# Separate weight buffers for the conditional long-list pass of the MoE layer

A Trainium2 kernel in Tile, reviewed for correctness before it was run.

## The reference

~~~python
import numpy as np
import jax
import jax.numpy as jnp
def _softmax(x, axis=-1):
    return jax.nn.softmax(x, axis=axis)
def _gelu(x):
    return jax.nn.gelu(x, approximate=True)
def _silu(x):
    return jax.nn.silu(x)
def _sigmoid(x):
    return jax.nn.sigmoid(x)
def _layernorm(x, axis=-1, eps=1e-05):
    m = jnp.mean(x, axis=axis, keepdims=True)
    v = jnp.var(x, axis=axis, keepdims=True)
    return (x - m) / jnp.sqrt(v + eps)
def _scatter_add(tgt, idx, src, axis=0):
    return tgt.at[idx].add(src)
def _segment_sum(src, seg, n):
    return jax.ops.segment_sum(src, seg, n)
kernel_name = 'mk_perceiver_d1_seqx_r2_348fa1'
def setup_inputs(seed: int=0):
    np.random.seed(seed)
    _w = jnp.asarray
    def _rec_inputs():
        import jax
        import jax.numpy as jnp
        _rk = jax.random.key(seed)
        x = -0.0003929 + 0.9999 * jax.random.normal(jax.random.fold_in(_rk, 1), (32, 32, 512), jnp.float32)
        _lenS = 32 - jax.random.randint(jax.random.fold_in(_rk, 7), (32,), 0, max(1, 32 // 4) + 1, jnp.int32)
        _lenS2 = 257 - jax.random.randint(jax.random.fold_in(_rk, 8), (32,), 0, max(1, 257 // 4) + 1, jnp.int32)
        _ctx_768P = jax.random.normal(jax.random.fold_in(_rk, 11), (32, 16, 384), jnp.float32)
        _ctx_768c = jax.random.dirichlet(jax.random.fold_in(_rk, 511), 0.3 * jnp.ones((16,), jnp.float32), (32, 257))
        _ctx_768t = jnp.einsum('bsk,bkd->bsd', _ctx_768c, _ctx_768P)
        _ctx_768t = _ctx_768t * jax.lax.rsqrt(jnp.mean(jnp.square(_ctx_768t)) + 1e-12) * 0.953939
        ctx_768 = -7.36909e-05 + 0.999899 * (_ctx_768t + 0.3 * jax.random.normal(jax.random.fold_in(_rk, 611), (32, 257, 384), jnp.float32))
        return (x, ctx_768)
    x, ctx_768 = _rec_inputs()
    def _L0_xattn_setup():
        import jax, jax.numpy as jnp
        import numpy as np
        EPS = 1e-05
        def layernorm(x, g, b):
            mu = jnp.mean(x, axis=-1, keepdims=True)
            var = jnp.mean(jnp.square(x - mu), axis=-1, keepdims=True)
            return (x - mu) * jax.lax.rsqrt(var + EPS) * g + b
        key = jax.random.key(seed)
        ks = jax.random.split(key, 12)
        B, L1, L2 = (8, 1024, 1024)
        D1, D2, E = (512, 384, 512)
        s1, s2, se = (D1 ** (-0.5), D2 ** (-0.5), E ** (-0.5))
        return {'modality1': jax.random.normal(ks[0], (B, L1, D1), jnp.float32), 'modality2': jax.random.normal(ks[1], (B, L2, D2), jnp.float32), 'ln1_g': jnp.ones((D1,), jnp.float32), 'ln1_b': jnp.zeros((D1,), jnp.float32), 'ln2_g': jnp.ones((D2,), jnp.float32), 'ln2_b': jnp.zeros((D2,), jnp.float32), 'Wq': jax.random.normal(ks[2], (D1, E), jnp.float32) * s1, 'bq': jax.random.normal(ks[3], (E,), jnp.float32) * 0.01, 'Wk': jax.random.normal(ks[4], (D2, E), jnp.float32) * s2, 'bk': jax.random.normal(ks[5], (E,), jnp.float32) * 0.01, 'Wv': jax.random.normal(ks[6], (D2, E), jnp.float32) * s2, 'bv': jax.random.normal(ks[7], (E,), jnp.float32) * 0.01, 'Wo': jax.random.normal(ks[8], (E, D1), jnp.float32) * se, 'bo': jax.random.normal(ks[9], (D1,), jnp.float32) * 0.01}
    _L0_xattn_all = _L0_xattn_setup()
    _L0_xattn_in = {k: v for k, v in _L0_xattn_all.items() if k in ('ln1_g', 'ln1_b', 'ln2_g', 'ln2_b', 'Wq', 'bq', 'Wk', 'bk', 'Wv', 'bv', 'Wo', 'bo')}
    del _L0_xattn_all
    def _L0_attn_setup():
        import jax, jax.numpy as jnp
        import numpy as np
        EMBED_DIM = 512
        NUM_HEADS = 16
        HEAD_DIM = EMBED_DIM // NUM_HEADS
        def apply_rope(x):
            B, T, H, D = x.shape
            half = D // 2
            theta = 10000.0 ** (-jnp.arange(half, dtype=x.dtype) / half)
            freqs = jnp.arange(T, dtype=x.dtype)[:, None] * theta[None, :]
            cos = freqs.reshape(1, T, 1, half)
            sin = jnp.sin(freqs).reshape(1, T, 1, half)
            cos = jnp.cos(freqs).reshape(1, T, 1, half)
            x1, x2 = (x[..., :half], x[..., half:])
            return jnp.concatenate([x1 * cos - x2 * sin, x1 * sin + x2 * cos], axis=-1)
        key = jax.random.key(seed)
        ks = jax.random.split(key, 9)
        s = 1.0 / np.sqrt(EMBED_DIM)
        inp = {'x': jax.random.normal(ks[0], (4, 1024, EMBED_DIM), dtype=jnp.float32), 'Wq': jax.random.uniform(ks[1], (EMBED_DIM, EMBED_DIM), jnp.float32, -s, s), 'bq': jnp.zeros((EMBED_DIM,), jnp.float32), 'Wk': jax.random.uniform(ks[2], (EMBED_DIM, EMBED_DIM), jnp.float32, -s, s), 'bk': jnp.zeros((EMBED_DIM,), jnp.float32), 'Wv': jax.random.uniform(ks[3], (EMBED_DIM, EMBED_DIM), jnp.float32, -s, s), 'bv': jnp.zeros((EMBED_DIM,), jnp.float32), 'Wo': jax.random.uniform(ks[4], (EMBED_DIM, EMBED_DIM), jnp.float32, -s, s), 'bo': jnp.zeros((EMBED_DIM,), jnp.float32)}
        return inp
    _L0_attn_all = _L0_attn_setup()
    _L0_attn_in = {k: v for k, v in _L0_attn_all.items() if k in ('Wq', 'bq', 'Wk', 'bk', 'Wv', 'bv', 'Wo', 'bo')}
    del _L0_attn_all
    def _L0_ffn_setup():
        import jax, jax.numpy as jnp
        import numpy as np
        DIM = 512
        NUM_EXPERTS = 8
        ACTIVE_EXPERTS = 2
        EXPERT_DIM = 1024
        key = jax.random.key(seed)
        k1, k2, k3, k4 = jax.random.split(key, 4)
        x = jax.random.normal(k1, (1, 1024, DIM), dtype=jnp.float32)
        gate_w = jax.random.normal(k2, (NUM_EXPERTS, DIM), dtype=jnp.float32) * 0.02
        balance_bias = jnp.zeros((NUM_EXPERTS,), dtype=jnp.float32)
        w1 = jax.random.normal(k3, (NUM_EXPERTS, EXPERT_DIM, DIM), dtype=jnp.float32) * 0.02
        w2 = jax.random.normal(k4, (NUM_EXPERTS, DIM, EXPERT_DIM), dtype=jnp.float32) * 0.02
        return {'x': x, 'gate_w': gate_w, 'balance_bias': balance_bias, 'w1': w1, 'w2': w2}
    _L0_ffn_all = _L0_ffn_setup()
    _L0_ffn_in = {k: v for k, v in _L0_ffn_all.items() if k in ('gate_w', 'balance_bias', 'w1', 'w2')}
    del _L0_ffn_all
    return {'x': x, 'ctx_768': ctx_768, 'L0_xattn_ln1_g': _L0_xattn_in['ln1_g'], 'L0_xattn_ln1_b': _L0_xattn_in['ln1_b'], 'L0_xattn_ln2_g': _L0_xattn_in['ln2_g'], 'L0_xattn_ln2_b': _L0_xattn_in['ln2_b'], 'L0_xattn_Wq': _L0_xattn_in['Wq'], 'L0_xattn_bq': _L0_xattn_in['bq'], 'L0_xattn_Wk': _L0_xattn_in['Wk'], 'L0_xattn_bk': _L0_xattn_in['bk'], 'L0_xattn_Wv': _L0_xattn_in['Wv'], 'L0_xattn_bv': _L0_xattn_in['bv'], 'L0_xattn_Wo': _L0_xattn_in['Wo'], 'L0_xattn_bo': _L0_xattn_in['bo'], 'L0_attn_Wq': _L0_attn_in['Wq'], 'L0_attn_bq': _L0_attn_in['bq'], 'L0_attn_Wk': _L0_attn_in['Wk'], 'L0_attn_bk': _L0_attn_in['bk'], 'L0_attn_Wv': _L0_attn_in['Wv'], 'L0_attn_bv': _L0_attn_in['bv'], 'L0_attn_Wo': _L0_attn_in['Wo'], 'L0_attn_bo': _L0_attn_in['bo'], 'L0_ffn_gate_w': _L0_ffn_in['gate_w'], 'L0_ffn_balance_bias': _L0_ffn_in['balance_bias'], 'L0_ffn_w1': _L0_ffn_in['w1'], 'L0_ffn_w2': _L0_ffn_in['w2']}
def reference(x, ctx_768, L0_xattn_ln1_g, L0_xattn_ln1_b, L0_xattn_ln2_g, L0_xattn_ln2_b, L0_xattn_Wq, L0_xattn_bq, L0_xattn_Wk, L0_xattn_bk, L0_xattn_Wv, L0_xattn_bv, L0_xattn_Wo, L0_xattn_bo, L0_attn_Wq, L0_attn_bq, L0_attn_Wk, L0_attn_bk, L0_attn_Wv, L0_attn_bv, L0_attn_Wo, L0_attn_bo, L0_ffn_gate_w, L0_ffn_balance_bias, L0_ffn_w1, L0_ffn_w2):
    import jax
    import jax.numpy as jnp
    def _L0_xattn_ref(modality1, modality2, ln1_g, ln1_b, ln2_g, ln2_b, Wq, bq, Wk, bk, Wv, bv, Wo, bo):
        import jax, jax.numpy as jnp
        import numpy as np
        EPS = 1e-05
        def layernorm(x, g, b):
            mu = jnp.mean(x, axis=-1, keepdims=True)
            var = jnp.mean(jnp.square(x - mu), axis=-1, keepdims=True)
            return (x - mu) * jax.lax.rsqrt(var + EPS) * g + b
        E = Wq.shape[1]
        scaling = E ** (-0.5)
        x1 = layernorm(modality1, ln1_g, ln1_b)
        x2 = layernorm(modality2, ln2_g, ln2_b)
        q = x1 @ Wq + bq
        k = x2 @ Wk + bk
        v = x2 @ Wv + bv
        scores = jnp.einsum('bqe,bke->bqk', q, k) * scaling
        attn = jax.nn.softmax(scores, axis=-1)
        ctx = jnp.einsum('bqk,bke->bqe', attn, v)
        return ctx @ Wo + bo
    def _L0_attn_ref(x, Wq, bq, Wk, bk, Wv, bv, Wo, bo):
        import jax, jax.numpy as jnp
        import numpy as np
        EMBED_DIM = 512
        NUM_HEADS = 16
        HEAD_DIM = EMBED_DIM // NUM_HEADS
        def apply_rope(x):
            B, T, H, D = x.shape
            half = D // 2
            theta = 10000.0 ** (-jnp.arange(half, dtype=x.dtype) / half)
            freqs = jnp.arange(T, dtype=x.dtype)[:, None] * theta[None, :]
            cos = freqs.reshape(1, T, 1, half)
            sin = jnp.sin(freqs).reshape(1, T, 1, half)
            cos = jnp.cos(freqs).reshape(1, T, 1, half)
            x1, x2 = (x[..., :half], x[..., half:])
            return jnp.concatenate([x1 * cos - x2 * sin, x1 * sin + x2 * cos], axis=-1)
        B, T, C = x.shape
        H, D = (NUM_HEADS, HEAD_DIM)
        q = (x @ Wq.T + bq).reshape(B, T, H, D)
        k = (x @ Wk.T + bk).reshape(B, T, H, D)
        v = (x @ Wv.T + bv).reshape(B, T, H, D)
        q = apply_rope(q)
        k = apply_rope(k)
        scores = jnp.einsum('bthd,bshd->bhts', q, k) / np.sqrt(D).astype(x.dtype)
        attn = jax.nn.softmax(scores, axis=-1)
        out = jnp.einsum('bhts,bshd->bthd', attn, v).reshape(B, T, C)
        return out @ Wo.T + bo
    def _L0_ffn_ref(x, gate_w, balance_bias, w1, w2):
        import jax, jax.numpy as jnp
        import numpy as np
        DIM = 512
        NUM_EXPERTS = 8
        ACTIVE_EXPERTS = 2
        EXPERT_DIM = 1024
        B, S, D = x.shape
        T = B * S
        xf = x.reshape(T, D)
        gate_logits = jnp.einsum('td,ed->te', xf, gate_w)
        gate_scores = jax.nn.sigmoid(gate_logits + balance_bias)
        topk_scores, topk_idx = jax.lax.top_k(gate_scores, ACTIVE_EXPERTS)
        topk_scores = topk_scores / (topk_scores.sum(axis=-1, keepdims=True) + 1e-06)
        comb = jnp.zeros((T, NUM_EXPERTS), dtype=x.dtype)
        comb = comb.at[jnp.arange(T)[:, None], topk_idx].add(topk_scores)
        h = jax.nn.silu(jnp.einsum('td,ehd->teh', xf, w1))
        expert_out = jnp.einsum('teh,edh->ted', h, w2)
        out = jnp.einsum('te,ted->td', comb, expert_out)
        return out.reshape(B, S, D)
    x = x + _L0_xattn_ref(_layernorm(x, axis=-1), ctx_768, L0_xattn_ln1_g, L0_xattn_ln1_b, L0_xattn_ln2_g, L0_xattn_ln2_b, L0_xattn_Wq, L0_xattn_bq, L0_xattn_Wk, L0_xattn_bk, L0_xattn_Wv, L0_xattn_bv, L0_xattn_Wo, L0_xattn_bo)
    x = x + _L0_attn_ref(_layernorm(x, axis=-1), L0_attn_Wq, L0_attn_bq, L0_attn_Wk, L0_attn_bk, L0_attn_Wv, L0_attn_bv, L0_attn_Wo, L0_attn_bo)
    x = x + _L0_ffn_ref(_layernorm(x, axis=-1), L0_ffn_gate_w, L0_ffn_balance_bias, L0_ffn_w1, L0_ffn_w2)
    return x
_drawn_inputs = setup_inputs
def setup_inputs(seed=0):
    import zlib
    import numpy as np
    out = dict(_drawn_inputs(seed))
    spreads = {'L0_xattn_ln1_g': (1.0, 0.2),
     'L0_xattn_ln1_b': (0.0, 0.376),
     'L0_xattn_ln2_g': (1.0, 0.2),
     'L0_xattn_ln2_b': (0.0, 0.1),
     'L0_attn_bq': (0.0, 0.8),
     'L0_attn_bk': (0.0, 0.8),
     'L0_attn_bv': (0.0, 0.1),
     'L0_attn_bo': (0.0, 0.1),
     'L0_ffn_balance_bias': (0.0, 0.1)}
    factors = {'L0_xattn_bq': 27.769,
     'L0_xattn_bk': 64.0,
     'L0_xattn_bv': 5.362,
     'L0_xattn_bo': 4.322,
     'L0_attn_Wq': 3.067,
     'L0_attn_Wk': 2.801}
    for name, (base, spread) in spreads.items():
        noise = np.random.default_rng([zlib.crc32(name.encode()), seed]).standard_normal(out[name].shape)
        drawn = base * np.exp(spread * noise) if base else spread * noise
        out[name] = jnp.asarray(drawn.astype(out[name].dtype))
    for name, factor in factors.items():
        out[name] = (out[name] * factor).astype(out[name].dtype)
    return out
~~~

## The kernel before

This version deadlocked:

~~~text
DeadlockException: Deadlock detected!
Tile w1_4068 (needed by I-4067, BassTileConditionalBlock from kernel.py::643) is waiting for a slot of tag 'ew' of pool 'experts' (bufs=3); only 2 of that tag's slots are held (by w1_505, w2_508), but this control-flow block can't start until as many are free as its body uses.
If the tiles on a line above must be live at the same time, raise bufs= for their tag or give some of them another tag.
  line 702, in kernel: with tile.TileContext(nc) as tc:
~~~

~~~python
from contextlib import ExitStack
import concourse.bass as bass
import concourse.tile as tile
from concourse import mybir
from concourse.bass import ts
from concourse.masks import make_identity
from concourse._compat import with_exitstack
F32 = mybir.dt.float32
I32 = mybir.dt.int32
U32 = mybir.dt.uint32
AF = mybir.ActivationFunctionType
ALU = mybir.AluOpType
AX = mybir.AxisListType
PSUM = bass.MemoryType.PSUM
P = 128
EPS = 1e-5
T = 32
S = 257
NK = 256
D = 512
DC = 384
KD = D // P
KC = DC // P
HD = 32
NH = D // HD
NTT = 8
NE = 8
FF = 1024
KF = FF // P
LIST = NTT * P
CAP = 384
YI, YC, YW = D, D + 4, D + 16
XSCALE = D ** -0.5
ASCALE = HD ** -0.5
G1, B1, G2, B2, BQ, BK, BV, NCOL = 0, 4, 8, 11, 14, 18, 22, 26
RBO, RAQ, RAK, RAV, RAO, RBB, NROW = 0, 512, 1024, 1536, 2048, 2560, 2568
CCOS, CSIN, CTRI, NCON = 0, 32, 64, 128
@with_exitstack
def tile_perceiver_layer(
    ctx: ExitStack,
    tc: tile.TileContext,
    x: bass.AP,
    ctx_768: bass.AP,
    cols: bass.AP,
    rows: bass.AP,
    consts: bass.AP,
    xWq: bass.AP,
    xWkT: bass.AP,
    xWv: bass.AP,
    xWo: bass.AP,
    aWqT: bass.AP,
    aWkT: bass.AP,
    aWvT: bass.AP,
    aWoT: bass.AP,
    gateT: bass.AP,
    w1T: bass.AP,
    w2T: bass.AP,
    out: bass.AP,
):
    nc = tc.nc
    cpool = ctx.enter_context(tc.tile_pool(name="const", bufs=1))
    xpool = ctx.enter_context(tc.tile_pool(name="xres", bufs=1))
    spool = ctx.enter_context(tc.tile_pool(name="small", bufs=4))
    ewp = ctx.enter_context(tc.tile_pool(name="experts", bufs=3))
    ps = ctx.enter_context(tc.tile_pool(name="ps", bufs=4, space=PSUM))
    x_sb = xpool.tile([P, NTT, D], F32, name="x_sb")
    for t in range(NTT):
        nc.sync.dma_start(x_sb[:, t, :], x[ts(t, P), :])
    col = cpool.tile([P, NCOL], F32, name="col")
    nc.sync.dma_start(col, cols)
    con = cpool.tile([P, NCON], F32, name="con")
    nc.sync.dma_start(con, consts)
    gw = cpool.tile([P, KD, NE], F32, name="gw")
    nc.sync.dma_start(gw, gateT.rearrange("(k p) e -> p k e", p=P))
    ident = cpool.tile([P, P], F32, name="ident")
    make_identity(nc, ident)
    mhalf = cpool.tile([P, 16], F32, name="mhalf")
    nc.gpsimd.memset(mhalf, -0.5)
    def evac_scale_bias(i, o, src, scale, bias):
        if i % 2 == 0:
            nc.scalar.activation(o, src, AF.Identity, bias=bias, scale=scale)
        else:
            nc.vector.tensor_scalar(o, src, scale, bias, ALU.mult, ALU.add)
    def evac(i, o, src):
        if i % 2 == 0:
            nc.scalar.copy(o, src)
        else:
            nc.vector.tensor_copy(o, src)
    def rstd_of(mv, n):
        ve = spool.tile([P, n], F32, tag="ve", name="ve")
        nc.vector.tensor_scalar_add(ve, mv[:, :, 1], EPS)
        rs = spool.tile([P, n], F32, tag="rs", name="rs")
        nc.gpsimd.tensor_tensor(rs, ve, mhalf[:, :n], ALU.pow)
        return rs
    def stats_of(src, mv):
        st = spool.tile([P, nc.vector.BN_STATS_DIM], F32, tag="st", name="st")
        nc.vector.bn_stats(st, src)
        nc.vector.bn_aggr(mv, st)
    def normalize(o, src):
        mv = spool.tile([P, 1, 2], F32, tag="mv1", name="mv")
        stats_of(src, mv[:, 0, :])
        rs = rstd_of(mv, 1)
        nc.vector.tensor_scalar(
            o, src, mv[:, 0, 0:1], rs, ALU.subtract, ALU.mult
        )
    def load_expert(dst, src):
        for k in range(2):
            n = src.shape[0] // 2
            nc.gpsimd.dma_start(
                dst.rearrange("p (h r) -> p h r", h=2)[:, k, :].rearrange(
                    "p (k f) -> p k f", f=src.shape[1]
                ),
                src[ts(k, n), :].rearrange("(k p) f -> p k f", p=P),
            )
    def expert_weights(e):
        w1 = ewp.tile([P, KD * FF], F32, tag="ew", name="w1")
        load_expert(w1, w1T[e])
        w2 = ewp.tile([P, KF * D], F32, tag="ew", name="w2")
        load_expert(w2, w2T[e])
        return (
            w1.rearrange("p (k f) -> p k f", f=FF),
            w2.rearrange("p (k f) -> p k f", f=D),
        )
    with ExitStack() as attn:
        wp = attn.enter_context(tc.tile_pool(name="weights", bufs=4))
        rp = attn.enter_context(tc.tile_pool(name="rows", bufs=1))
        def load_weight(src, name):
            k, n = src.shape[0] // P, src.shape[1]
            w = wp.tile([P, KD, D], F32, tag="w", name=name)
            wv = w.rearrange("p k d -> p (k d)")[:, : k * n].rearrange(
                "p (k n) -> p k n", n=n
            )
            nc.scalar.dma_start(wv, src.rearrange("(k p) n -> p k n", p=P))
            return wv
        wq = load_weight(xWq, "wq")
        wkT = load_weight(xWkT, "wkT")
        wv = load_weight(xWv, "wv")
        wo = load_weight(xWo, "wo")
        row = rp.tile([P, NROW], F32, name="row")
        nc.scalar.dma_start(row, rows.broadcast_to([P, NROW]))
        with ExitStack() as xa:
            fm = xa.enter_context(tc.tile_pool(name="fm", bufs=2))
            qp = xa.enter_context(tc.tile_pool(name="qp", bufs=1))
            cx = xa.enter_context(tc.tile_pool(name="cx", bufs=2))
            wk = xa.enter_context(tc.tile_pool(name="xwork", bufs=2))
            ps2 = xa.enter_context(tc.tile_pool(name="psx", bufs=4, space=PSUM))
            q2T = qp.tile([P, KC, NTT * P], F32, name="q2T")
            qb = qp.tile([P, NTT], F32, name="qb")
            def load_ctx(g):
                n = cx.tile([P, 4, 2, DC], F32, tag="n", name="n")
                for b in range(4):
                    nc.sync.dma_start(
                        n[:, b],
                        ctx_768[4 * g + b, 0:NK, :].rearrange(
                            "(p c) d -> p c d", c=2
                        ),
                    )
                nl = cx.tile([P, DC], F32, tag="nl", name="nl")
                for b in range(4):
                    nc.sync.dma_start(
                        nl[ts(b, T), :],
                        ctx_768[4 * g + b, NK : NK + 1, :].broadcast_to([T, DC]),
                    )
                return n, nl
            loaded = {0: load_ctx(0), 1: load_ctx(1)}
            for h in range(2):
                x1T = fm.tile([P, KD, 4 * P], F32, tag="fm", name="x1T")
                for i in range(4):
                    t = 4 * h + i
                    y = wk.tile([P, D], F32, tag="y", bufs=3, name="y")
                    normalize(y, x_sb[:, t, :])
                    y2 = wk.tile([P, D], F32, tag="y", bufs=3, name="y2")
                    normalize(y2, y)
                    pt = ps2.tile([P, KD, P], F32, tag="pt", name="pt")
                    for k in range(KD):
                        nc.tensor.transpose(pt[:, k, :], y2[:, ts(k, P)], ident)
                    for k in range(KD):
                        evac_scale_bias(
                            k,
                            x1T[:, k, ts(i, P)],
                            pt[:, k, :],
                            col[:, G1 + k : G1 + k + 1],
                            col[:, B1 + k : B1 + k + 1],
                        )
                qT = fm.tile([P, KD, 4 * P], F32, tag="fm", name="qT")
                for e in range(KD):
                    pq = ps.tile([P, D], F32, tag="ps", name="pq")
                    for k in range(KD):
                        nc.tensor.matmul(
                            pq, wq[:, k, ts(e, P)], x1T[:, k, :],
                            start=(k == 0), stop=(k == KD - 1),
                        )
                    nc.scalar.activation(
                        qT[:, e, :], pq, AF.Identity,
                        bias=col[:, BQ + e : BQ + e + 1],
                    )
                for c in range(KC):
                    pq = ps.tile([P, D], F32, tag="ps", name="pq2")
                    for e in range(KD):
                        nc.tensor.matmul(
                            pq, wkT[:, e, ts(c, P)], qT[:, e, :],
                            start=(e == 0), stop=(e == KD - 1),
                        )
                    evac(c, q2T[:, c, ts(h, 4 * P)], pq)
                pb = ps.tile([P, D], F32, tag="ps", name="pb")
                for i in range(4):
                    for e in range(KD):
                        nc.tensor.matmul(
                            pb[:, i : i + 1],
                            qT[:, e, ts(i, P)],
                            col[:, BK + e : BK + e + 1],
                            start=(e == 0), stop=(e == KD - 1),
                        )
                nc.vector.tensor_copy(qb[:, ts(h, 4)], pb[:, 0:4])
            aq = load_weight(aWqT, "aq")
            ak = load_weight(aWkT, "ak")
            experts = {0: expert_weights(0)}
            for h in range(2):
                cT = fm.tile([P, KD, 4 * P], F32, tag="fm", name="cT")
                for i in range(4):
                    g = 4 * h + i
                    n, nl = loaded.pop(g)
                    mv = spool.tile([P, 9, 2], F32, tag="mv9", name="mv9")
                    for r in range(8):
                        stats_of(n[:, r // 2, r % 2, :], mv[:, r, :])
                    stats_of(nl, mv[:, 8, :])
                    rs = rstd_of(mv, 9)
                    for r in range(9):
                        v = n[:, r // 2, r % 2, :] if r < 8 else nl
                        nc.vector.tensor_scalar(
                            v, v, mv[:, r, 0:1], rs[:, r : r + 1],
                            ALU.subtract, ALU.mult,
                        )
                    x2T = cx.tile([P, KC, 4, S], F32, tag="x2T", name="x2T")
                    for c in range(KC):
                        sc = col[:, G2 + c : G2 + c + 1]
                        bi = col[:, B2 + c : B2 + c + 1]
                        for bp in range(2):
                            pt = ps2.tile([P, 2, 2, P], F32, tag="pt", name="pt")
                            for j in range(4):
                                nc.tensor.transpose(
                                    pt[:, j // 2, j % 2, :],
                                    n[:, 2 * bp + j // 2, j % 2, ts(c, P)],
                                    ident,
                                )
                            evac_scale_bias(
                                c + bp,
                                x2T[:, c, 2 * bp : 2 * bp + 2, 0:NK],
                                pt.rearrange("p b c k -> p b (c k)"),
                                sc, bi,
                            )
                    pt = ps2.tile([P, 4, P], F32, tag="pt", name="ptl")
                    for c in range(KC):
                        nc.tensor.transpose(pt[:, c, :], nl[:, ts(c, P)], ident)
                    for c in range(KC):
                        nc.vector.tensor_scalar(
                            x2T[:, c, :, NK : NK + 1],
                            pt[:, c, :].rearrange("p (b q) -> p b q", q=T)[:, :, 0:1],
                            col[:, G2 + c : G2 + c + 1],
                            col[:, B2 + c : B2 + c + 1],
                            ALU.mult, ALU.add,
                        )
                    pscore = ps.tile([P, D], F32, tag="ps", name="pscore")
                    for c in range(KC):
                        for b in range(4):
                            nc.tensor.matmul(
                                pscore[ts(b, T), 0:S],
                                q2T[:, c, g * P + b * T : g * P + (b + 1) * T],
                                x2T[:, c, b, :],
                                start=(c == 0), stop=(c == KC - 1),
                            )
                    sc = wk.tile([P, S], F32, tag="sc", name="sc")
                    nc.vector.tensor_scalar_add(sc, pscore[:, 0:S], qb[:, g : g + 1])
                    mx = spool.tile([P, 1], F32, tag="mx", name="mx")
                    nc.vector.reduce_max(mx, sc, axis=AX.X)
                    nm = spool.tile([P, 1], F32, tag="nm", name="nm")
                    nc.vector.tensor_scalar_mul(nm, mx, -XSCALE)
                    ex = wk.tile([P, S], F32, tag="ex", name="ex")
                    sm = spool.tile([P, 1], F32, tag="sm", name="sm")
                    nc.scalar.activation(
                        ex, sc, AF.Exp, bias=nm, scale=XSCALE, accum_out=sm
                    )
                    rc = spool.tile([P, 1], F32, tag="rc", name="rc")
                    nc.vector.reciprocal(rc, sm)
                    el = spool.tile([P, 1], F32, tag="el", name="el")
                    nc.vector.tensor_mul(el, ex[:, NK : NK + 1], rc)
                    pt = ps2.tile([P, 4, P], F32, tag="pt", name="pte")
                    for c in range(2):
                        nc.tensor.transpose(pt[:, c, :], ex[:, ts(c, P)], ident)
                    eT = wk.tile([P, 2, P], F32, tag="eT", name="eT")
                    nc.scalar.copy(eT, pt[:, 0:2, :])
                    pc = ps.tile([P, D], F32, tag="ps", name="pc")
                    for c in range(2):
                        for b in range(4):
                            nc.tensor.matmul(
                                pc[ts(b, T), 0:DC],
                                eT[:, c, ts(b, T)],
                                n[:, b, c, :],
                                start=(c == 0), stop=(c == 1),
                            )
                    cm = wk.tile([P, DC], F32, tag="y", bufs=3, name="cm")
                    nc.scalar.activation(cm, pc[:, 0:DC], AF.Copy, scale=rc)
                    cr = wk.tile([P, DC], F32, tag="y", bufs=3, name="cr")
                    nc.vector.scalar_tensor_tensor(
                        cr, nl, el, cm, op0=ALU.mult, op1=ALU.add
                    )
                    if g + 2 < NTT:
                        loaded[g + 2] = load_ctx(g + 2)
                    pt = ps2.tile([P, 4, P], F32, tag="pt", name="ptc")
                    for c in range(KC):
                        nc.tensor.transpose(pt[:, c, :], cr[:, ts(c, P)], ident)
                    for c in range(KC):
                        evac_scale_bias(
                            c,
                            cT[:, c, ts(i, P)],
                            pt[:, c, :],
                            col[:, G2 + c : G2 + c + 1],
                            col[:, B2 + c : B2 + c + 1],
                        )
                vT = fm.tile([P, KD, 4 * P], F32, tag="fm", name="vT")
                for e in range(KD):
                    pv = ps.tile([P, D], F32, tag="ps", name="pv")
                    for c in range(KC):
                        nc.tensor.matmul(
                            pv, wv[:, c, ts(e, P)], cT[:, c, :],
                            start=(c == 0), stop=(c == KC - 1),
                        )
                    nc.scalar.activation(
                        vT[:, e, :], pv, AF.Identity,
                        bias=col[:, BV + e : BV + e + 1],
                    )
                for i in range(4):
                    t = 4 * h + i
                    po = ps.tile([P, D], F32, tag="ps", name="po")
                    for e in range(KD):
                        nc.tensor.matmul(
                            po, vT[:, e, ts(i, P)], wo[:, e, :],
                            start=(e == 0), stop=(e == KD - 1),
                        )
                    ob = wk.tile([P, D], F32, tag="y", bufs=3, name="ob")
                    nc.vector.tensor_add(ob, po, row[:, RBO : RBO + D])
                    nc.vector.tensor_add(x_sb[:, t, :], x_sb[:, t, :], ob)
        av = load_weight(aWvT, "av")
        ao = load_weight(aWoT, "ao")
        with ExitStack() as sa:
            wk = sa.enter_context(tc.tile_pool(name="swork", bufs=2))
            psq = sa.enter_context(tc.tile_pool(name="psq", bufs=1, space=PSUM))
            for t in range(NTT):
                y = wk.tile([P, D], F32, tag="y", name="sy")
                normalize(y, x_sb[:, t, :])
                pt = ps.tile([P, KD, P], F32, tag="ps", name="spt")
                for k in range(KD):
                    nc.tensor.transpose(pt[:, k, :], y[:, ts(k, P)], ident)
                yT = wk.tile([P, KD, P], F32, tag="yT", name="yT")
                nc.scalar.copy(yT, pt)
                qk = wk.tile([P, 2, D], F32, tag="qk", name="qk")
                for j, (w, r) in enumerate(((aq, RAQ), (ak, RAK))):
                    pp = ps.tile([P, D], F32, tag="ps", name="pp")
                    for k in range(KD):
                        nc.tensor.matmul(
                            pp, yT[:, k, :], w[:, k, :],
                            start=(k == 0), stop=(k == KD - 1),
                        )
                    nc.vector.tensor_add(qk[:, j, :], pp, row[:, r : r + D])
                v = wk.tile([P, D], F32, tag="v", name="v")
                pp = ps.tile([P, D], F32, tag="ps", name="ppv")
                for k in range(KD):
                    nc.tensor.matmul(
                        pp, yT[:, k, :], av[:, k, :],
                        start=(k == 0), stop=(k == KD - 1),
                    )
                nc.vector.tensor_add(v, pp, row[:, RAV : RAV + D])
                qk3 = qk.rearrange("p j (h d) -> p (j h) d", d=HD)
                r1 = wk.tile([P, 2 * NH, HD], F32, tag="r1", name="r1")
                r2 = wk.tile([P, 2 * NH, HD], F32, tag="r2", name="r2")
                hh = HD // 2
                def per_head(c, n):
                    return con[:, c : c + n].unsqueeze(1).to_broadcast([P, 2 * NH, n])
                nc.gpsimd.tensor_tensor(r1, qk3, per_head(CCOS, HD), ALU.mult)
                nc.vector.tensor_tensor(
                    r2[:, :, 0:hh], qk3[:, :, hh:HD], per_head(CSIN, hh), ALU.mult
                )
                nc.vector.tensor_tensor(
                    r2[:, :, hh:HD], qk3[:, :, 0:hh], per_head(CSIN + hh, hh), ALU.mult
                )
                nc.vector.tensor_tensor(r1, r1, r2, ALU.add)
                r1f = r1.rearrange("p h d -> p (h d)")
                qkT = wk.tile([P, 2 * KD, P], F32, tag="qkT", name="qkT")
                for j in range(2):
                    pt = ps.tile([P, KD, P], F32, tag="ps", name="spt2")
                    for k in range(KD):
                        nc.tensor.transpose(
                            pt[:, k, :], r1f[:, ts(KD * j + k, P)], ident
                        )
                    nc.scalar.copy(qkT[:, ts(j, KD), :], pt)
                pq = psq.tile([P, 4, KD, P], F32, tag="pq", name="pqs")
                for k in range(KD):
                    for b in range(4):
                        for m in range(4):
                            nc.tensor.matmul(
                                pq[ts(b, T), m, 0, ts(k, T)],
                                qkT[ts(m, HD), k, ts(b, T)],
                                qkT[ts(m, HD), KD + k, ts(b, T)],
                                start=True, stop=True,
                            )
                sv = pq[:, :, 0, :].rearrange("p m (k s) -> p m k s", s=T)
                mx = spool.tile([P, 4, KD], F32, tag="smx", name="smx")
                nc.vector.tensor_reduce(mx, sv, AX.X, ALU.max)
                ex = wk.tile([P, NH, T], F32, tag="sex", name="sex")
                nc.vector.tensor_tensor(
                    ex.rearrange("p (m k) s -> p m k s", k=KD),
                    sv,
                    mx.unsqueeze(3).to_broadcast([P, 4, KD, T]),
                    ALU.subtract,
                )
                nc.scalar.activation(ex, ex, AF.Exp, scale=ASCALE)
                sm = spool.tile([P, NH], F32, tag="ssm", name="ssm")
                nc.vector.reduce_sum(sm, ex, axis=AX.X)
                rc = spool.tile([P, NH], F32, tag="src", name="src")
                nc.vector.reciprocal(rc, sm)
                at = wk.tile([P, NH, T], F32, tag="at", name="at")
                nc.vector.tensor_tensor(
                    at, ex, rc.unsqueeze(2).to_broadcast([P, NH, T]), ALU.mult
                )
                aT = wk.tile([P, NH, T], F32, tag="aT", name="aT")
                nc.vector.transpose(
                    aT.rearrange("p h q -> p (h q)"), at.rearrange("p h s -> p (h s)")
                )
                po = psq.tile([P, 4, KD, P], F32, tag="pq", name="pos")
                for k in range(KD):
                    for m in range(4):
                        for b in range(4):
                            hd = 4 * k + m
                            nc.tensor.matmul(
                                po[ts(m, HD), b, 0, ts(k, T)],
                                v[ts(b, T), ts(hd, HD)],
                                aT[ts(b, T), KD * m + k, :],
                                start=True, stop=True,
                            )
                oT = wk.tile([P, KD, 4, T], F32, tag="oT", name="oT")
                nc.vector.tensor_copy(
                    oT.rearrange("p k b q -> p b k q"),
                    po[:, :, 0, :].rearrange("p b (k q) -> p b k q", q=T),
                )
                pp = ps.tile([P, D], F32, tag="ps", name="ppo")
                for k in range(KD):
                    nc.tensor.matmul(
                        pp, oT[:, k].rearrange("p b q -> p (b q)"), ao[:, k, :],
                        start=(k == 0), stop=(k == KD - 1),
                    )
                ob = wk.tile([P, D], F32, tag="sob", name="sob")
                nc.vector.tensor_add(ob, pp, row[:, RAO : RAO + D])
                nc.vector.tensor_add(x_sb[:, t, :], x_sb[:, t, :], ob)
        bb = cpool.tile([P, NE], F32, name="bb")
        nc.vector.tensor_copy(bb, row[:, RBB : RBB + NE])
    rt = ctx.enter_context(tc.tile_pool(name="route", bufs=2))
    keep = ctx.enter_context(tc.tile_pool(name="keep", bufs=1))
    fw = ctx.enter_context(tc.tile_pool(name="fwork", bufs=2))
    hp = ctx.enter_context(tc.tile_pool(name="hid", bufs=2))
    psf = ctx.enter_context(tc.tile_pool(name="psf", bufs=4, space=PSUM))
    dp = ctx.enter_context(tc.tile_pool(name="lists", bufs=1, space=bass.MemoryType.DRAM))
    xs_d = dp.tile([NE * LIST, YW], F32, name="xs_d")
    iof = keep.tile([P, NE], F32, name="iof")
    nc.gpsimd.iota(
        iof, pattern=[[1, NE]], base=0, channel_multiplier=0,
        allow_small_or_imprecise_dtypes=True,
    )
    ebase = keep.tile([P, NE], F32, name="ebase")
    nc.gpsimd.iota(
        ebase, pattern=[[LIST, NE]], base=0, channel_multiplier=0,
        allow_small_or_imprecise_dtypes=True,
    )
    slot = keep.tile([P, LIST // P], F32, name="slot")
    nc.gpsimd.iota(
        slot, pattern=[[P, LIST // P]], base=0, channel_multiplier=1,
        allow_small_or_imprecise_dtypes=True,
    )
    tok = keep.tile([P, NTT], I32, name="tok")
    nc.gpsimd.iota(tok, pattern=[[P, NTT]], base=0, channel_multiplier=1)
    ones = keep.tile([P, P], F32, name="ones")
    nc.gpsimd.memset(ones, 1.0)
    before = keep.tile([P, P], F32, name="before")
    nc.gpsimd.affine_select(
        out=before, in_=ones, pattern=[[1, P]], base=0, channel_multiplier=-1,
        compare_op=ALU.is_gt, fill=0.0,
    )
    for t in range(NTT):
        nc.sync.dma_start(out[ts(t, P), :], x_sb[:, t, :])
    scatters = []
    cum = None
    for t in range(NTT):
        y = rt.tile([P, YW], F32, tag="fy", bufs=4, name="fy")
        normalize(y[:, 0:D], x_sb[:, t, :])
        pt = ps.tile([P, KD, P], F32, tag="ps", name="fpt")
        for k in range(KD):
            nc.tensor.transpose(pt[:, k, :], y[:, ts(k, P)], ident)
        yT = rt.tile([P, KD, P], F32, tag="fyT", name="fyT")
        evac(t, yT, pt)
        pg = psf.tile([P, D], F32, tag="psf", name="pg")
        for k in range(KD):
            nc.tensor.matmul(
                pg[:, 0:NE], yT[:, k, :], gw[:, k, :],
                start=(k == 0), stop=(k == KD - 1),
            )
        lg = rt.tile([P, NE], F32, tag="lg", name="lg")
        nc.vector.tensor_add(lg, pg[:, 0:NE], bb)
        top = rt.tile([P, 8], F32, tag="top", name="top")
        nc.vector.max(top, lg)
        best = rt.tile([P, 8], U32, tag="best", name="best")
        nc.vector.max_index(best, top, lg)
        m = rt.tile([P, 2, NE], F32, tag="m", name="m")
        nc.vector.tensor_tensor(
            m,
            iof.unsqueeze(1).to_broadcast([P, 2, NE]),
            best[:, 0:2].unsqueeze(2).to_broadcast([P, 2, NE]),
            ALU.is_equal,
        )
        mk = rt.tile([P, NE], F32, tag="mk", name="mk")
        nc.vector.tensor_add(mk, m[:, 0, :], m[:, 1, :])
        pr = psf.tile([P, D], F32, tag="psf", name="pr")
        nc.tensor.matmul(pr[:, 0:NE], before, mk, start=True, stop=(cum is None))
        if cum is not None:
            nc.tensor.matmul(pr[:, 0:NE], ones, cum, start=False, stop=True)
            nxt = keep.tile([P, NE], F32, name=f"cum{t}")
            nc.gpsimd.tensor_tensor(nxt, cum, mk, ALU.add)
            cum = nxt
        else:
            cum = keep.tile([P, NE], F32, name="cum0")
            nc.gpsimd.tensor_copy(cum, mk)
        dst = rt.tile([P, NE], F32, tag="dst", name="dst")
        nc.vector.tensor_add(dst, pr[:, 0:NE], ebase)
        dm = rt.tile([P, 2, NE], F32, tag="dm", name="dm")
        nc.vector.tensor_tensor(
            dm, m, dst.unsqueeze(1).to_broadcast([P, 2, NE]), ALU.mult
        )
        place = rt.tile([P, 2], F32, tag="place", name="place")
        nc.vector.tensor_reduce(place, dm, AX.X, ALU.add)
        pi = rt.tile([P, 2], I32, tag="pi", bufs=4, name="pi")
        nc.vector.tensor_copy(pi, place)
        en = rt.tile([P, 2], F32, tag="en", name="en")
        nc.scalar.activation(en, top[:, 0:2], AF.Exp, scale=-1.0)
        nc.vector.tensor_scalar_add(en, en, 1.0)
        sg = rt.tile([P, 2], F32, tag="sg2", name="sg2")
        nc.vector.reciprocal(sg, en)
        den = rt.tile([P, 1], F32, tag="den", name="den")
        nc.vector.reduce_sum(den, sg, axis=AX.X)
        nc.vector.tensor_scalar_add(den, den, 1e-6)
        rden = rt.tile([P, 1], F32, tag="rden", name="rden")
        nc.vector.reciprocal(rden, den)
        c2 = rt.tile([P, 2], F32, tag="c2", name="c2")
        nc.vector.tensor_scalar_mul(c2, sg, rden)
        cb = rt.tile([P, NE], F32, tag="cb", name="cb")
        nc.vector.tensor_scalar_mul(cb, m[:, 0, :], c2[:, 0:1])
        nc.vector.scalar_tensor_tensor(
            y[:, YC : YC + NE], m[:, 1, :], c2[:, 1:2], cb, op0=ALU.mult, op1=ALU.add
        )
        nc.gpsimd.tensor_copy(y[:, YI : YI + 1].bitcast(I32), tok[:, t : t + 1])
        nc.gpsimd.memset(y[:, YI + 1 : YC], 0.0)
        for j in range(2):
            s = nc.gpsimd.indirect_dma_start(
                out=xs_d[:, :],
                out_offset=bass.IndirectOffsetOnAxis(ap=pi[:, j : j + 1], axis=0),
                in_=y,
                in_offset=None,
                bounds_check=NE * LIST - 1,
                oob_is_err=False,
            )
            for p in scatters:
                tc.declare_no_dep(s.ins, p.ins, reason="rows of their own")
            scatters.append(s)
    pn = psf.tile([P, D], F32, tag="psf", name="pn")
    nc.tensor.matmul(pn[:, 0:NE], ones, cum, start=True, stop=True)
    cnt = keep.tile([P, NE], F32, name="cnt")
    nc.vector.tensor_copy(cnt, pn[:, 0:NE])
    most = keep.tile([P, 1], F32, name="most")
    nc.vector.reduce_max(most, cnt, axis=AX.X)
    mosti = keep.tile([P, 1], I32, name="mosti")
    nc.vector.tensor_copy(mosti, most)
    full = [P, NE, LIST // P]
    taken = keep.tile(full, I32, name="taken")
    nc.vector.tensor_tensor(
        taken,
        slot.unsqueeze(1).to_broadcast(full),
        cnt.unsqueeze(2).to_broadcast(full),
        ALU.is_lt,
    )
    idx = keep.tile(full, I32, name="idx")
    nc.gpsimd.iota(
        idx, pattern=[[0, NE], [0, LIST // P]], base=NTT * P, channel_multiplier=1
    )
    def expert_rows(e, w1, w2, c0, nb):
        n = nb * P
        xs = fw.tile([P, CAP // P, YW], F32, tag="xs", name="xs")
        r0 = e * LIST + c0 * P
        nc.sync.dma_start(
            xs[:, 0:nb, :],
            xs_d[r0 : r0 + n, :].rearrange("(c p) w -> p c w", p=P),
        )
        nc.vector.copy_predicated(
            idx[:, e, c0 : c0 + nb],
            taken[:, e, c0 : c0 + nb],
            xs[:, 0:nb, YI : YI + 1].rearrange("p c o -> p (c o)").bitcast(I32),
        )
        xT = fw.tile([P, KD, CAP], F32, tag="xT", name="xT")
        for c in range(nb):
            pt = ps.tile([P, KD, P], F32, tag="ps", name="xpt")
            for k in range(KD):
                nc.tensor.transpose(pt[:, k, :], xs[:, c, ts(k, P)], ident)
            evac(c, xT[:, :, ts(c, P)], pt)
        hT = hp.tile([P, KF, CAP], F32, tag="hT", name="hT")
        for f in range(KF):
            ph = ps.tile([P, D], F32, tag="ps", name="ph")
            for k in range(KD):
                nc.tensor.matmul(
                    ph[:, 0:n], w1[:, k, ts(f, P)], xT[:, k, 0:n],
                    start=(k == 0), stop=(k == KD - 1),
                )
            sg = fw.tile([P, CAP], F32, tag="sg", bufs=3, name="sg")
            nc.scalar.activation(sg[:, 0:n], ph[:, 0:n], AF.Sigmoid)
            nc.vector.tensor_mul(hT[:, f, 0:n], ph[:, 0:n], sg[:, 0:n])
        for c in range(nb):
            po = psf.tile([P, D], F32, tag="psf", name="fpo")
            for f in range(KF):
                nc.tensor.matmul(
                    po, hT[:, f, ts(c, P)], w2[:, f, :],
                    start=(f == 0), stop=(f == KF - 1),
                )
            ob = fw.tile([P, D], F32, tag="fob", bufs=3, name="fob")
            nc.vector.tensor_scalar_mul(ob, po, xs[:, c, YC + e : YC + e + 1])
            nc.gpsimd.indirect_dma_start(
                out=out,
                out_offset=bass.IndirectOffsetOnAxis(
                    ap=idx[:, e, c0 + c : c0 + c + 1], axis=0
                ),
                in_=ob,
                in_offset=None,
                bounds_check=NTT * P + P - 1,
                oob_is_err=True,
                compute_op=ALU.add,
            )
    nmax = nc.values_load(mosti[0:1, 0:1], min_val=0, max_val=NTT * P)
    for c0 in range(CAP // P, LIST // P, CAP // P):
        with tc.If(nmax > c0 * P):
            for e in range(NE):
                w1, w2 = expert_weights(e)
                expert_rows(e, w1, w2, c0, min(CAP // P, LIST // P - c0))
    for e in range(NE):
        w1, w2 = experts.pop(e)
        if e + 1 < NE:
            experts[e + 1] = expert_weights(e + 1)
        expert_rows(e, w1, w2, 0, CAP // P)
def kernel(**inputs):
    import numpy as np
    import concourse.bacc as bacc
    from concourse.bass_utils import run_bass_kernel_spmd
    a = {k: np.asarray(v) for k, v in inputs.items()}
    def feat(name):
        return a[name].reshape(-1, P).T
    half = HD // 2
    theta = np.float32(10000.0) ** (-np.arange(half, dtype=np.float32) / half)
    freq = np.arange(T, dtype=np.float32)[:, None] * theta[None, :]
    cos, sin = np.cos(freq), np.sin(freq)
    rope = np.concatenate([cos, cos, -sin, sin], axis=1)
    tri = np.tril(np.ones((NE, NE)), -1).reshape(1, NE * NE)
    consts = np.concatenate(
        [np.tile(rope, (P // T, 1)), np.tile(tri, (P, 1))], axis=1
    )
    named = {
        "x": a["x"].reshape(NTT * P, D),
        "ctx_768": a["ctx_768"],
        "cols": np.concatenate(
            [feat("L0_xattn_" + n) for n in ("ln1_g", "ln1_b", "ln2_g", "ln2_b", "bq", "bk", "bv")],
            axis=1,
        ),
        "rows": np.concatenate(
            [a[n] for n in ("L0_xattn_bo", "L0_attn_bq", "L0_attn_bk", "L0_attn_bv", "L0_attn_bo", "L0_ffn_balance_bias")]
        ).reshape(1, NROW),
        "consts": consts.astype(np.float32),
        "xWq": a["L0_xattn_Wq"],
        "xWkT": a["L0_xattn_Wk"].T,
        "xWv": a["L0_xattn_Wv"],
        "xWo": a["L0_xattn_Wo"],
        "aWqT": a["L0_attn_Wq"].T,
        "aWkT": a["L0_attn_Wk"].T,
        "aWvT": a["L0_attn_Wv"].T,
        "aWoT": a["L0_attn_Wo"].T,
        "gateT": a["L0_ffn_gate_w"].T,
        "w1T": a["L0_ffn_w1"].transpose(0, 2, 1),
        "w2T": a["L0_ffn_w2"].transpose(0, 2, 1),
    }
    nc = bacc.Bacc("TRN2", target_bir_lowering=False, num_devices=1)
    arrays, args = {}, {}
    for name, v in named.items():
        v = np.ascontiguousarray(v)
        arrays[f"in_{name}_dram"] = v
        args[name] = nc.dram_tensor(
            f"in_{name}_dram", v.shape, mybir.dt.from_np(v.dtype), kind="ExternalInput"
        ).ap()
    args["out"] = nc.dram_tensor(
        "out_0_dram", (NTT * P + P, D), F32, kind="ExternalOutput"
    ).ap()
    with tile.TileContext(nc) as tc:
        tile_perceiver_layer(tc, **args)
    r = run_bass_kernel_spmd(nc, [arrays], core_ids=[0])
    return r.results[0]["out_0_dram"][: NTT * P].reshape(a["x"].shape)
~~~

## The change

The overflow pass, which runs only when some expert's list is longer than `CAP` rows, streamed its weights through the `experts` pool. Expert 0's prefetched `w1` and `w2` already hold two of that pool's three slots. The change gives the overflow pass its own two-slot pool, `long`, through a new pool argument of `expert_weights`. The prefetched tiles stay resident across the conditional blocks, and the main loop keeps its three-slot rotation.

~~~diff
--- before.py
+++ after.py
@@ -111,9 +111,9 @@
                     "p (k f) -> p k f", f=src.shape[1]
                 ),
                 src[ts(k, n), :].rearrange("(k p) f -> p k f", p=P),
             )
-    def expert_weights(e):
+    def expert_weights(e, ewp=ewp):
         w1 = ewp.tile([P, KD * FF], F32, tag="ew", name="w1")
         load_expert(w1, w1T[e])
         w2 = ewp.tile([P, KF * D], F32, tag="ew", name="w2")
         load_expert(w2, w2T[e])
@@ -637,13 +637,14 @@
                 bounds_check=NTT * P + P - 1,
                 oob_is_err=True,
                 compute_op=ALU.add,
             )
+    lw = ctx.enter_context(tc.tile_pool(name="long", bufs=2))
     nmax = nc.values_load(mosti[0:1, 0:1], min_val=0, max_val=NTT * P)
     for c0 in range(CAP // P, LIST // P, CAP // P):
         with tc.If(nmax > c0 * P):
             for e in range(NE):
-                w1, w2 = expert_weights(e)
+                w1, w2 = expert_weights(e, lw)
                 expert_rows(e, w1, w2, c0, min(CAP // P, LIST // P - c0))
     for e in range(NE):
         w1, w2 = experts.pop(e)
         if e + 1 < NE:
~~~

## The check

The check is the build for the chip, then a run in the instruction-level simulator with its race detector on. The run must end, and the outputs must be finite and agree with the reference within bounds. The ways it can end:

A. it passes
B. a data race: two accesses to the same memory (SBUF, PSUM or DRAM) that nothing orders, a PSUM bank conflict among them
C. a semaphore race: a wait that different increments can meet, or an increment or clear that is not ordered with a wait and can change what the wait sees
D. deadlock or hang: instructions wait on each other for ever, whether the build finds the cycle, the simulator stops, or the run times out
E. NaN or inf turns up in an output or on the way
F. wrong values: finite, but they differ from the reference by more than the check allows
G. a read of memory that was never written or still holds another tile's data, or an access out of bounds
H. the build refuses the kernel: no space, an operand or instruction that the hardware rules do not allow, or a check of the builder such as low-precision accumulation
I. the chip stops the program with an error

## The review, before the run

**Slots at the conditional.** The old block needed `ew` slots of `experts` while `w1_505` and `w2_508` were held until the main loop.
- The body now calls `expert_weights(e, lw)`. Each trip keeps at most `w1` and `w2` live, and `long` has two slots.
- Expert e+1's `w1` takes the slot freed by expert e's `ph` matmuls. Its `w2` takes the slot freed by the `fpo` matmuls. Neither depends on a later load.
- `range(3, 8, 3)` gives two blocks, c0 = 3 and c0 = 6, with nb = 3 and 2. The second block finds both `long` slots free once the first ends.
- The other tags in the body (`xs`, `xT`, `hT`, `sg`, `fob`, `ps`, `psf`) hold only tiles whose earlier readers can finish. Main-loop tiles of those tags come later in code order.

**Main-loop rotation.** With `w1(0)`, `w2(0)` and `w1(1)` resident, `w2(1)` waits for `w1(0)`. That slot is released by PE work which does not need `w2(1)`. There is no cycle.

**SBUF space.**
- Constants, `x_sb`, small tiles and experts (48 KiB) come to about 68 KiB.
- Route adds about 13, keep 2, fwork 35, hid 24 and `long` 32. The total is about 174 KiB of roughly 208.
- The cross-attention phase is tighter, at about 201 KiB, but `long` opens after those pools close.

**PSUM.** `ps` takes 4 banks. `psx`, `psq` and `psf` take 4 each, and no two of those three are open together. In self-attention, different row tiles write different banks, and single-shot groups lose no partial sum to a start flag.

**List construction.** `before` is strictly upper in [p, m], so `pr` counts earlier tokens, and `cum` adds earlier tiles. Ranks plus `ebase` (1024 per expert) give unique rows, which supports `declare_no_dep`. Readers of `xs_d` must still wait for all 16 scatters. That rests on Tile keeping every writer in its history.

**Padding rows.**
- The average list is 256 rows while 384 are loaded, so `xs` holds never-written DRAM, which is NaN.
- `copy_predicated` under `taken` leaves a padding index at 1024 + p, one distinct trash row per partition, and `out` has P extra rows.
- A NaN token stays in its own column through `ph` and its own partition through `fpo`.
- The PE transpose must move data rather than multiply by identity zeros. Otherwise NaN would spread over a 128-token block.
- The returned slice drops the trash rows.

**Least trusted place.** `in_=y` scatters all 528 columns. Writes cover 0:512, 512, 513:516 and 516:524. Columns 524:528 are never written, and `route` lies where attention weights lay. No later compute reads those columns, so values are safe. A strict check on stale bytes could refuse the DMA.

**Adds into `out`.** The base copy and the accumulating DMAs hit the same tensor, so Tile orders them. Indices are unique within each DMA and reach at most 1151, equal to the bound.

**Numerics and layout.**
- The key order (c, p) agrees between `x2T`, `ex` and `n`.
- The value path applies ln2 gain and bias after the weighted sum, which is valid since the weights sum to one.
- Head indices 4k+m match between `qkT`, `ex`, `aT` and `v`.
- The two halves of `load_expert` agree with the `w1` and `w2` views.
- Top-2 on logits equals top-2 on sigmoids.

**Conclusion.** The change removes the reported contention, fits the space and leaves the arithmetic alone. The early prefetch of expert 0 explains the deadlock by itself. The remaining doubt is the unwritten columns and rows.

A 0.60, B 0.07, C 0.01, D 0.05, E 0.08, F 0.04, G 0.11, H 0.03, I 0.01

Forecast: A.

## The result

The version read memory that it had not written, or went out of bounds.

~~~text
RuntimeError: Attempt to read data for sbuf tensor fy_3498 (id: 480) accessed memory that's potentially conflicting with
  - aq_501 (line 129, id: 107)
~~~

## The repair

A later version passed the same check. Against the failing version:

~~~diff
--- before.py
+++ after.py
@@ -29,7 +29,7 @@
 KF = FF // P
 LIST = NTT * P
 CAP = 384
-YI, YC, YW = D, D + 4, D + 16
+YI, YC, YW = D, D + 8, D + 16
 XSCALE = D ** -0.5
 ASCALE = HD ** -0.5
 G1, B1, G2, B2, BQ, BK, BV, NCOL = 0, 4, 8, 11, 14, 18, 22, 26
@@ -484,6 +484,13 @@
         out=before, in_=ones, pattern=[[1, P]], base=0, channel_multiplier=-1,
         compare_op=ALU.is_gt, fill=0.0,
     )
+    zero = keep.tile([P, YW], F32, name="zero")
+    nc.gpsimd.memset(zero, 0.0)
+    for e in range(NE):
+        nc.sync.dma_start(
+            xs_d[ts(e, LIST), :].rearrange("(c p) w -> p c w", p=P),
+            zero.unsqueeze(1).to_broadcast([P, LIST // P, YW]),
+        )
     for t in range(NTT):
         nc.sync.dma_start(out[ts(t, P), :], x_sb[:, t, :])
     scatters = []
~~~

## Which parts matter

Each of these was run through the same check:

- only the part of the repair at lines 32 to 32 (from `YI, YC, YW = D, D + 4, D + 16`) of the failing version: produced NaN or inf ("NonfiniteError: xs_d_3477 has 121440 nan elements, 59.895833333333336%")
- only the part of the repair at lines 487 to 487 (from `for t in range(NTT):`) of the failing version: read memory that it had not written, or went out of bounds, as before

## Why

The failing read is in the routing loop, which the change did not touch. The earlier version stopped in the build over the `ew` slots, so no run shown had executed this code before.

**The width of the row.** With `YI, YC, YW = D, D + 4, D + 16` and D = 512, these are YI = 512, YC = 516 and YW = 528. Each trip takes `y = rt.tile([P, YW], F32, tag="fy", bufs=4, name="fy")` and fills it in four places:
- `normalize(y[:, 0:D], ...)` writes columns 0 to 511.
- `nc.gpsimd.tensor_copy(y[:, YI : YI + 1].bitcast(I32), ...)` writes column 512.
- `nc.gpsimd.memset(y[:, YI + 1 : YC], 0.0)` writes columns 513 to 515.
- The `scalar_tensor_tensor` into `y[:, YC : YC + NE]` writes columns 516 to 523.

That is 512 + 1 + 3 + 8 = 524 columns. Columns 524 to 527 have no writer.

**The read.** Both scatters of a trip pass `in_=y`, the whole tile, so the DMA reads all 528 columns. The `route` pool is opened after the `attn` stack has closed the `weights` pool, and the message shows an `fy` tile lying over bytes of `aq`. The bytes of the four unwritten columns therefore still belong to the attention weight loaded by `load_weight(aWqT, "aq")`. The simulator reports exactly that: `fy_3498` "accessed memory that's potentially conflicting with" `aq_501`.

**What removes it.** Setting YC to `D + 8` moves the coefficients to columns 520 to 527, and the same memset grows to columns 513 to 519. Now 512 + 1 + 7 + 8 = 528, so every column the scatter reads has been written. Readers use `YC + e`, so they follow. This cures the read rather than silencing the check. The run of this line alone confirms it: the `fy` message is gone and a different error appears.

**What the rest of the repair does.** The zero fill does not touch the reported fault; run alone, it fails as before. It removes a second fault that the first had hidden. `expert_rows` loads `nb * P` rows of `xs_d` whatever the list's length, and only the scatters write `xs_d`.

The message of the partial run fits this. Its 121440 NaN elements at 59.895833 % give 202752 elements read, which is 384 × 528, one load with nb = 3. And 121440 / 528 = 230, so 230 of the 384 rows were unwritten and 154 had been scattered.

The eight fills of `xs_d[ts(e, LIST), :]` cover all 8 × 1024 rows at full width, and they precede the scatters in code order. The padding rows become finite. The mask `taken` still keeps their `idx` on the trash rows, so a zero in column YI is never used as a token number.

Both parts are needed to pass, and the pool change under review has no part in either fault.

**Not settled.** The partial run's message does not say which expert's load it was, or whether it belongs to the c0 = 3 block or to the main loop, since both load 384 rows. Shrinking YW to `D + 12`, so that the row ends at column 523, should close the first gap as well (not run).

## On a chip

By the code, the reported read would do no harm on a chip: four columns of stale weights would be copied into `xs_d` columns that later loads copy into `xs` but nothing computes with, since compute reads only columns 0 to 512 and `YC + e`. The unwritten rows of `xs_d` are less certain: their sums go to trash rows of `out`, but nothing shown settles whether a NaN left in DRAM would stay out of other tokens when it passes through the PE transpose.

## The review in hindsight

The review found the fault and chose another letter. Its least trusted place lists the writes to `y`, states that "Columns 524:528 are never written, and `route` lies where attention weights lay", and adds that "A strict check on stale bytes could refuse the DMA".

"No later compute reads those columns, so values are safe." is true by the code; the step that went wrong is letting it settle the forecast. It answers whether the result is right, not whether a read takes place. The scatter with `in_=y` is itself the read of the stale bytes. Having counted 524 written columns against 528 read, the review had the whole case for G and gave it 0.11.

The padding rows went the same way. The review wrote "`xs` holds never-written DRAM, which is NaN" and then argued that the NaN stays in trash rows. The run with only the YC line shows the check stops on the NaN in `xs_d` itself, wherever the values would end up.

It was right that the separate pool ends the slot contention: the run got past the build and into the simulator.

## What to carry to other kernels

When a padded tile is handed whole to a DMA, add up the distinct columns its writers cover and compare the sum with the tile's width. A DMA copy is a read: the simulator refused the stale bytes here although no compute uses them, and it stopped on the unwritten DRAM rows although their results were bound for dropped rows. Do the same for a DRAM buffer filled by scatter and loaded at fixed capacity: check that it is filled before the scatters, in an order something enforces, or that the load covers only what was written. When a change cures a build failure, review the whole kernel as if it were new, the code before the change included, because it may never have run.
